# A change to a kernel

A Trainium2 kernel in Tile for eight cores. Each change is traced through the code before it is run; then its result is given, and at the end why.

## The inputs

From the reference program:

~~~python
kernel_name = 'mk_adj_preln_d2_adj_r2_103d2d'
_drawn_inputs = setup_float32
def setup_float32(seed: int=0):
    np.random.seed(seed)
    _w = jnp.asarray
    def _rec_inputs():
        import jax
        import jax.numpy as jnp
        _gk = jax.random.key(0)
        x = -0.000929 + 1 * jax.random.normal(jax.random.fold_in(_gk, 1), (4096, 128), jnp.float32)
        _w = (1.0 + jnp.arange(4096, dtype=jnp.float32)) ** (-0.5)
        _w = _w / _w.mean()
        _pij = jnp.clip(0.000976562 * _w[:, None] * _w[None, :], 0.0, 1.0)
        _a = jax.random.uniform(jax.random.fold_in(_gk, 2), (4096, 4096)) < _pij
        _a = jnp.logical_or(_a, jnp.eye(4096, dtype=bool))
        _af = _a.astype(jnp.float32)
        adj = _af
        return (x, adj)
    x, adj = _rec_inputs()
    def _L0_gnn_setup():
        import jax, jax.numpy as jnp
        import numpy as np
        N = 4096
        D = 128
        EDGE_P = 0.005
        key = jax.random.key(0)
        kx, ka, kb = jax.random.split(key, 3)
        x = jax.random.normal(kx, (N, D), dtype=jnp.float32)
        adj = (jax.random.uniform(ka, (N, N)) < EDGE_P).astype(jnp.float32)
        adj = jnp.maximum(adj, jnp.eye(N, dtype=jnp.float32))
        beta = jax.random.uniform(kb, (1,), dtype=jnp.float32)
        return {'x': x, 'adj': adj, 'beta': beta}
    _L0_gnn_all = _L0_gnn_setup()
    _L0_gnn_in = {k: v for k, v in _L0_gnn_all.items() if k in ('beta',)}
    del _L0_gnn_all
    def _L1_gnn_setup():
        import jax, jax.numpy as jnp
        import numpy as np
        key = jax.random.key(0)
        k1, k2, k3, k4 = jax.random.split(key, 4)
        n, in_dim, out_dim = (8192, 128, 128)
        h = jax.random.normal(k1, (n, in_dim), dtype=jnp.float32)
        adj = jax.random.uniform(k2, (n, n), dtype=jnp.float32)
        W_self = jax.random.normal(k3, (in_dim, out_dim), dtype=jnp.float32) * (1.0 / np.sqrt(in_dim))
        W_neigh = jax.random.normal(k4, (in_dim, out_dim), dtype=jnp.float32) * (1.0 / np.sqrt(in_dim))
        return {'h': h, 'adj': adj, 'W_self': W_self, 'W_neigh': W_neigh}
    _L1_gnn_all = _L1_gnn_setup()
    _L1_gnn_in = {k: v for k, v in _L1_gnn_all.items() if k in ('W_self', 'W_neigh')}
    del _L1_gnn_all
    return {'x': x, 'adj': adj, 'L0_gnn_beta': _L0_gnn_in['beta'], 'L1_gnn_W_self': _L1_gnn_in['W_self'], 'L1_gnn_W_neigh': _L1_gnn_in['W_neigh']}
def setup_float32(seed=0):
    import zlib
    import numpy as np
    out = dict(_drawn_inputs(seed))
    spreads = {}
    factors = {}
    for name, (base, spread) in spreads.items():
        noise = np.random.default_rng([zlib.crc32(name.encode()), seed]).standard_normal(out[name].shape)
        drawn = base * np.exp(spread * noise) if base else spread * noise
        out[name] = jnp.asarray(drawn.astype(out[name].dtype))
    for name, factor in factors.items():
        out[name] = (out[name] * factor).astype(out[name].dtype)
    return out
def setup_inputs():
    return {k: jnp.asarray(v).astype(jnp.bfloat16) for k, v in setup_float32(0).items()}
~~~

## The kernel

This version passes the check below.

~~~python
from concourse import mybir
import concourse.bass as bass
from concourse.masks import make_identity
A = mybir.ActivationFunctionType
O = mybir.AluOpType
E = mybir.EngineType
BF = mybir.dt.bfloat16
F32 = mybir.dt.float32
I32 = mybir.dt.int32
BETA_SAFE = 30.0
ORDER = """
T.0.0 S.1:A S.0:B T.0.1 X.1 S.5:D S.2:C X.0 M.1:dve S.3:A X.2 S.6:B M.0:pool X.3 PV.1 M.2:dve X.5 S.11:A
M.3:pool PV.0 X.6 S.7:D T.1.1 X.11 S.8:B PV.2 X.7 T.1.0 PV.3 S.4:A X.8 ri.0 M.7:dve M.6:pool S.12:D X.4 x1.0
S.10:B M.5:dve PV.7 X.12 st.0 PV.5 ag.0 z1.0 M.4:pool T.2.0 S.9:A X.10 tp.0:D PV.6 zt.0:act T.2.1 S.13:B X.9
gp.0:D rs.0 X.13 PV.4 T.3.0 S.14:A M.8:pool g.0:act S.15:B ri.1 X.14 M.11:dve gs.0:D x1.1 PV.11 X.15 M.10:dve
bc.0 M.14.0:pool st.1 PV.8 M.9:dve PV.10 ag.1 T.3.1 rs.1 PV.9 L.1.0.0 M.12.0:pool L.1.0.1 z1.1 M.14.1:dve
L.0.0.0 tp.1:B L.0.0.1 M.12.1:dve zt.1:act PV.14 M.15.1:dve M.13.1:pool ri.2 M.15.0:dve gp.1:B PV.12 g.1:act
x1.2 M.13.0:dve PV.15 bc.1 st.2 base.0 PV.13 ag.2 z1.2 rs.2 L.2.0.0 ri.3 L.2.0.1 x1.3 tp.2:B L.3.0.0 st.3
zt.2:act L.3.0.1 ag.3 L.2.1.0 z1.3 rs.3 gp.2:D L.2.1.1 g.2:dve tp.3:B L.3.1.0 zt.3:dve L.3.1.1 bc.2 gs.2:D
gp.3:B L.1.1.0 base.2 g.3:act L.1.1.1 L.0.1.0 bc.3 L.0.1.1 gs.3:D gs.1:B base.3 L.0.2.0 base.1 L.1.2.0 L.0.2.1
L.1.2.1 L.0.3.0 L.0.3.1 L.1.3.0 rd.0 L.1.3.1 f.0 L.2.2.0 rd.1 L.2.2.1 send.0 L.2.3.0 f.1 L.2.3.1 send.1 L.3.2.0
rd.2 L.3.2.1 f.2 L.3.3.0 L.3.3.1 send.2 rd.3 f.3 send.3
""".split()
def input_shard_spec():
    rows = (("core_a", "core_b", "hbm"), None)
    return {"x": rows, "adj": rows}
def kernel(tc, ins, outs):
    nc = tc.nc
    x, adj, beta = ins["x"], ins["adj"], ins["L0_gnn_beta"]
    wself, wneigh = ins["L1_gnn_W_self"], ins["L1_gnn_W_neigh"]
    out = outs[0]
    groups = [list(range(8))]
    xv = x.rearrange("(p s) d -> p s d", s=4)
    av = adj.rearrange("(kp j s) (kq c) -> s kq j kp c", kp=4, j=32, s=4, kq=4)
    ov = out.rearrange("(r p b t) d -> b p r (t d)", r=8, p=128, b=2, t=2)
    with tc.sbuf_pool(name="const", bufs=1) as cp, \
            tc.psum_pool(name="psum", bufs=1) as pp:
        def ct(shape, dt, name):
            return cp.tile(shape, dt, name=name)
        def bank(shape, dt, place, name):
            return pp.tile(shape, dt, name=name, offset=2048 * (2 * "ABCD".index(place[0]) + int(place[1])))
        def scores(tile):
            return bank([128, 2, 512], F32, tile + "0", "scores")
        xo = ct([128, 4, 128], BF, "xo")
        ident = ct([128, 128], BF, "ident")
        ws, wn = ct([128, 128], BF, "ws"), ct([128, 128], BF, "wn")
        bt, btf = ct([128, 1], BF, "bt"), ct([128, 1], F32, "btf")
        araw = [ct([128, 4, 1024], BF, f"araw{s}") for s in range(4)]
        aT = [ct([128, 8, 2, 128, 2], BF, f"aT{s}") for s in range(4)]
        es = [ct([128, 4, 128, 2], BF, f"e{i}") for i in range(16)]
        pts = [ct([128, 4, 128, 2], BF, f"pt{i}") for i in range(16)]
        mine_h = [ct([128, 2, 130], BF, f"mine_h{b}") for b in range(2)]
        mine_t = [ct([128, 128], BF, f"mine_t{s}") for s in range(4)]
        hq = ct([128, 4, 128], BF, "hq")
        every_h = [ct([128, 8, 2, 130], BF, f"every_h{b}") for b in range(2)]
        every_t = [ct([128, 8, 128], BF, f"every_t{s}") for s in range(4)]
        mine_g = [ct([128, 130], BF, f"mine_g{s}") for s in range(4)]
        every_g = [ct([128, 8, 130], BF, f"every_g{s}") for s in range(4)]
        mine_f = [ct([128, 128], BF, f"mine_f{s}") for s in range(4)]
        every_f = [ct([128, 8, 2, 128], BF, f"every_f{b}") for b in range(2)]
        again_g = [ct([128, 8, 128], BF, f"again_g{s}") for s in range(4)]
        again_f = [ct([128, 8, 128], BF, f"again_f{s}") for s in range(4)]
        st = ct([128, 4, 6], F32, "st")
        mv = ct([128, 4, 2], F32, "mv")
        z0 = ct([128, 4, 128], BF, "z0")
        sq = ct([128, 4, 128], BF, "sq")
        s2 = ct([128, 4], F32, "s2")
        rn = ct([128, 4], F32, "rn")
        rh = ct([128, 4], F32, "rh")
        hn = ct([128, 4, 128], BF, "hn")
        junk = ct([128, 512], BF, "junk")
        tiny, neghalf = ct([128, 2], F32, "tiny"), ct([128, 1], F32, "neghalf")
        je = ct([128, 1], F32, "je")
        bsq, flag = ct([128, 1], F32, "bsq"), ct([128, 1], I32, "flag")
        nc.vector.memset(junk[:], 0.0)
        nc.vector.memset(je[:], 0.0)
        with tc.collective(replica_groups=groups, sems=16,
                           shared_outs=[t[:] for t in every_h + every_t + every_g + every_f + again_g + again_f]) as cc, \
                tc.manual_schedule(engines={E.PE, E.Activation, E.DVE, E.Pool, E.SP}):
            def bcast(dst, src, k, pat, **sizes):
                cc.remote_dma_broadcast_einops(dst[:], src[:], remote_sem=cc.sems[k], repeat=pat, sizes=sizes or None)
                cc.wait_inc(cc.sems[k], 16, acquire=[dst[:]])
                return cc.last_trigger
            def load_adj(s, kq, kp0=0, kp1=4):
                return nc.sync.dma_start(
                    out=araw[s][kq * 32:(kq + 1) * 32, kp0:kp1],
                    in_=av[s, kq, :, kp0:kp1])
            def behind(load, trigger):
                tc.add_manual_dep(load.ins, trigger.ins.name,
                                  mybir.DependencyInfo(mybir.DependencyClass.Sync, mybir.DependencyReason.DATA),
                                  reason="order of transfers")
            nc.scalar.dma_start(out=bt[:], in_=beta[:].partition_broadcast(128))
            nc.sync.dma_start(out=xo[:], in_=xv)
            for kq in range(4):
                load_adj(0, kq)
            load_adj(1, 0)
            nc.sync.dma_start(out=wn[:], in_=wneigh[:, :])
            nc.sync.dma_start(out=ws[:], in_=wself[:, :])
            nc.scalar.activation(je[:], je[:], A.Sqrt)
            make_identity(nc, ident[:])
            nc.gpsimd.memset(tiny[:, 0:1], 1e-12)
            nc.gpsimd.memset(tiny[:, 1:2], 1e-5)
            nc.gpsimd.memset(neghalf[:], -0.5)
            for b in range(2):
                nc.gpsimd.memset(mine_h[b][:, :, 128:130], 1.0)
            for s in range(4):
                nc.gpsimd.memset(mine_g[s][:, 128:130], 1.0)
            def warmup(n):
                warm = scores("A")
                for i in range(n):
                    nc.tensor.matmul(warm[:, i % 2, :], junk[:, 0:128], junk[:], start=True, stop=True)
            def stat(s):
                nc.vector.bn_stats(st[:, s, :], xo[:, s, :])
            def aggr(s):
                nc.vector.bn_aggr(mv[:, s, :], st[:, s, :])
            def zero(s):
                nc.vector.tensor_scalar(z0[:, s, :], xo[:, s, :], mv[:, s, 0:1], 0.0, op0=O.subtract, op1=O.max)
            def square(s):
                nc.scalar.activation(sq[:, s, :], z0[:, s, :], A.Square, accum_out=s2[:, s:s + 1])
            def ssum(s0, s1):
                nc.vector.scalar_tensor_tensor(rn[:, s0:s1], mv[:, s0:s1, 1], 1e-7, s2[:, s0:s1],
                                               op0=O.mult, op1=O.add)
            def root(s0, s1):
                nc.scalar.activation(rn[:, s0:s1], rn[:, s0:s1], A.Sqrt, bias=tiny[:, 0:1])
            def recip(s0, s1):
                nc.vector.reciprocal(rn[:, s0:s1], rn[:, s0:s1])
            tps = [bank([128, 128], BF, ("C0", "D0", "C1", "D1")[s], "tps") for s in range(4)]
            def norm(s):
                scaled = nc.vector.tensor_scalar(hn[:, s, :], z0[:, s, :], rn[:, s:s + 1], None, op0=O.mult)
                nc.tensor.transpose(tps[s][:], hn[:, s, :], ident[:])
                return scaled
            def give(s):
                nc.vector.tensor_copy(mine_t[s][:], tps[s][:])
                return bcast(every_t[s], mine_t[s], s, "R p f -> S p R f")
            def value(s, eng):
                return eng.tensor_scalar(mine_h[s // 2][:, s % 2, 0:128], z0[:, s, :], rh[:, s:s + 1], None, op0=O.mult)
            def query(s):
                nc.scalar.activation(hq[:, s], mine_t[s][:], A.Copy, scale=btf[:, 0:1])
            stat(0), stat(1), aggr(0), aggr(1), zero(0), zero(1)
            square(0), square(1)
            stat(2), stat(3)
            ssum(0, 1), root(0, 1)
            aggr(2), aggr(3)
            ssum(1, 2), root(1, 2)
            zero(2)
            nc.vector.tensor_copy(btf[:], bt[:])
            recip(0, 1)
            zero(3)
            square(2), square(3)
            warmup(11)
            norm(0)
            recip(1, 2), norm(1)
            ssum(2, 4), root(2, 4)
            give(0)
            give(1)
            nc.scalar.activation(rh[:], mv[:, :, 1], A.Sqrt, bias=tiny[:, 1:2])
            query(0)
            warmup(3)
            query(1)
            nc.scalar.activation(je[:], je[:], A.Exp)
            recip(2, 4), norm(2)
            nc.vector.reciprocal(rh[:], rh[:])
            last_hn = norm(3)
            value(0, nc.vector)
            give(2)
            value(1, nc.vector)
            give(3)
            warmup(4)
            query(2), query(3)
            nc.gpsimd.tensor_tensor(bsq[:], btf[:], btf[:], op=O.mult)
            nc.gpsimd.tensor_scalar(flag[:], bsq[:], BETA_SAFE * BETA_SAFE, None, op0=O.is_gt)
            bcast(every_h[0], mine_h[0], 4, "R (j a) t f -> S (R j) a t f", a=8)
            behind(load_adj(1, 1), last_hn)
            load_adj(1, 2), load_adj(1, 3)
            value(2, nc.gpsimd)
            behind(load_adj(2, 0), value(3, nc.gpsimd))
            bcast(every_h[1], mine_h[1], 5, "R (j a) t f -> S (R j) a t f", a=8)
            for kq in range(1, 4):
                load_adj(2, kq)
            for hf in range(2):
                for kq in range(4):
                    load_adj(3, kq, 2 * hf, 2 * hf + 2)
            def T(s, hf):
                nc.vector.transpose(
                    aT[s][:].rearrange("p r b q t -> p (r b) (q t)").bitcast(F32).rearrange(
                        "p m (kp j) -> p kp m j", j=32)[:, 2 * hf:2 * hf + 2],
                    araw[s][:, 2 * hf:2 * hf + 2, :].bitcast(F32).rearrange("p kp (j m) -> p kp m j", m=16))
            sps, accs, agg = {}, {}, {}
            keys_t = [every_t[s][:].rearrange("d r (j a) -> d a (r j)", a=8) for s in range(4)]
            def S(i, tile):
                s, c = divmod(i, 4)
                b, r0 = c // 2, (c % 2) * 4
                sps[i] = sp = scores(tile)[:].rearrange("p a (m t q) -> p (a m) t q", t=2, q=128)
                for rr in range(4):
                    for par in range(2):
                        nc.tensor.matmul(sp[:, rr, par, :], keys_t[2 * b + par][:, r0 + rr], hq[:, s, :],
                                         start=True, stop=True)
            def X(i):
                nc.scalar.activation(es[i][:].rearrange("p m q t -> p m t q"), sps[i], A.Exp)
            def M(i, *where):
                *hf, eng = where
                q0, q1 = (64 * hf[0], 64 * hf[0] + 64) if hf else (0, 128)
                s, c = divmod(i, 4)
                b, r0 = c // 2, (c % 2) * 4
                eng.tensor_tensor(pts[i][:, :, q0:q1], es[i][:, :, q0:q1], aT[s][:, r0:r0 + 4, b, q0:q1], op=O.mult)
            done = [0] * 4
            def PV(i):
                s, c = divmod(i, 4)
                b, r0 = c // 2, (c % 2) * 4
                if s not in accs:
                    accs[s] = bank([128, 129], F32, f"C{s % 2}", "acc")
                for rr in range(4):
                    for par in range(2):
                        nc.tensor.matmul(accs[s][:], pts[i][:, rr, :, par], every_h[b][:, r0 + rr, par, 0:129],
                                         start=(done[s] == 0), stop=(done[s] == 31))
                        done[s] += 1
            ri = [ct([128, 1], F32, f"ri{s}") for s in range(4)]
            x1 = [ct([128, 128], F32, f"x1_{s}") for s in range(4)]
            st1 = [ct([128, 6], F32, f"st1_{s}") for s in range(4)]
            mv1 = [ct([128, 2], F32, f"mv1_{s}") for s in range(4)]
            z1 = [ct([128, 128], BF, f"z1_{s}") for s in range(4)]
            z1t = [ct([128, 128], BF, f"z1t_{s}") for s in range(4)]
            rs = [ct([128, 1], F32, f"rs{s}") for s in range(4)]
            base = [ct([128, 128], F32, f"base{s}") for s in range(4)]
            rd = [ct([128, 1], F32, f"rd{s}") for s in range(4)]
            tp1, gp, gs = {}, {}, {}
            summed = [0] * 4
            def flip(s, tile):
                tp1[s] = bank([128, 128], BF, tile + "0", "tp1")
                nc.tensor.transpose(tp1[s][:], z1[s][:], ident[:])
            def project(dst, s, w, tile):
                dst[s] = bank([128, 128], F32, tile + "0", "proj")
                nc.tensor.matmul(dst[s][:], z1t[s][:], w[:], start=True, stop=True)
            def evac(s, eng):
                if eng is nc.scalar:
                    eng.copy(z1t[s][:], tp1[s][:])
                else:
                    eng.tensor_copy(z1t[s][:], tp1[s][:])
            def scale_g(s, eng):
                if eng is nc.scalar:
                    eng.activation(mine_g[s][:, 0:128], gp[s][:], A.Copy, scale=rs[s][:, 0:1])
                else:
                    eng.tensor_scalar(mine_g[s][:, 0:128], gp[s][:], rs[s][:, 0:1], None, op0=O.mult)
            def power(s):
                nc.gpsimd.tensor_scalar(rs[s][:], mv1[s][:, 1:2], 1e-5, None, op0=O.add)
                nc.gpsimd.tensor_tensor(rs[s][:], rs[s][:], neghalf[:], op=O.pow)
            def L1(s, sl, hf):
                if s not in agg:
                    agg[s] = bank([128, 129], F32, ("D1", "A0", "A1", "B1")[s], "agg")
                for r in range(4 * hf, 4 * hf + 4):
                    nc.tensor.matmul(agg[s][:], aT[s][:, r, sl // 2, :, sl % 2], every_g[sl][:, r, 0:129],
                                     start=(summed[s] == 0), stop=(summed[s] == 31))
                    summed[s] += 1
            V = nc.vector
            engines = {"dve": V, "pool": nc.gpsimd, "act": nc.scalar}
            def x_one(s):
                V.scalar_tensor_tensor(x1[s][:], accs[s][:, 0:128], ri[s][:, 0:1], xo[:, s, :], op0=O.mult, op1=O.add)
            def z_one(s):
                V.tensor_scalar(z1[s][:], x1[s][:], mv1[s][:, 0:1], 0.0, op0=O.subtract, op1=O.max)
            def own_part(s):
                V.scalar_tensor_tensor(base[s][:], gs[s][:], rs[s][:, 0:1], x1[s][:], op0=O.mult, op1=O.add)
            def degree(s):
                V.tensor_scalar(rd[s][:], agg[s][:, 128:129], 1.0, None, op0=O.max)
                V.reciprocal(rd[s][:], rd[s][:])
            def final(s):
                V.scalar_tensor_tensor(mine_f[s][:], agg[s][:, 0:128], rd[s][:, 0:1], base[s][:], op0=O.mult, op1=O.add)
            def send(s):
                dst = every_f[s // 2][:, :, s % 2, :]
                cc.remote_dma_broadcast_einops(dst, mine_f[s][:], remote_sem=cc.sems[10 + s], repeat="R p f -> S p R f")
                cc.wait_inc(cc.sems[10 + s], 16, acquire=[dst])
            steps = {
                "T": T, "S": S, "X": X, "PV": PV, "L": L1, "M": M,
                "ri": lambda s: V.reciprocal(ri[s][:], accs[s][:, 128:129]),
                "x1": x_one,
                "st": lambda s: V.bn_stats(st1[s][:], x1[s][:]),
                "ag": lambda s: V.bn_aggr(mv1[s][:], st1[s][:]),
                "z1": z_one, "rs": power, "tp": flip, "zt": evac,
                "gp": lambda s, tile: project(gp, s, wn, tile),
                "g": scale_g,
                "bc": lambda s: bcast(every_g[s], mine_g[s], 6 + s, "R (j a) f -> S (R j) a f", a=8),
                "gs": lambda s, tile: project(gs, s, ws, tile),
                "base": own_part, "rd": degree, "f": final, "send": send,
            }
            def shifted():
                rows = adj.rearrange("(p s) n -> s p n", s=4)
                anat = araw[0][:].rearrange("p a c -> p (a c)")
                sm = [araw[1 + h][:].rearrange("p a c -> p (a c)").bitcast(F32) for h in range(2)]
                pq = araw[3][:].rearrange("p a c -> p (a c)")
                turned = [pts[i][:].rearrange("p m q t -> p (m q t)").rearrange("p (r q) -> p r q", q=128)
                          for i in range(4)]
                zt, zq = ct([128, 128], BF, "zt"), ct([128, 128], BF, "zq")
                mx, den, col = ct([128, 2], F32, "mx"), ct([128, 2], F32, "den"), ct([128, 1], F32, "col")
                res = [ct([128, 128], F32, f"res{s}") for s in range(4)]
                own_g = [ct([128, 128], BF, f"own_g{s}") for s in range(4)]
                own_f = [ct([128, 128], BF, f"own_f{s}") for s in range(4)]
                def weigh(acc, src, rhs):
                    for k in range(4):
                        tp = bank([128, 8, 128], BF, "D0", "turn")
                        for r in range(8):
                            nc.tensor.transpose(tp[:, r, :], src[:, k, r], ident[:])
                        V.tensor_copy(turned[k], tp[:])
                        for r in range(8):
                            nc.tensor.matmul(acc[:], turned[k][:, r, :], rhs(k, r),
                                             start=(k == 0 and r == 0), stop=(k == 3 and r == 7))
                for s in range(4):
                    nc.sync.dma_start(out=anat, in_=rows[s])
                    for h in range(2):
                        V.tensor_scalar(sm[h].rearrange("q (k m) -> q k m", k=2),
                                        anat.rearrange("q (m k) -> q k m", k=4)[:, 2 * h:2 * h + 2],
                                        1.0, 1e9, op0=O.subtract, op1=O.mult)
                    for k in range(4):
                        ps = scores("AB"[k % 2])
                        for i in range(2):
                            nc.tensor.matmul(ps[:, i, :], hq[:, s],
                                             every_t[k][:, 4 * i:4 * i + 4, :].rearrange("p r d -> p (r d)"),
                                             start=True, stop=True)
                        part = sm[k // 2][:, 1024 * (k % 2):1024 * (k % 2) + 1024]
                        V.tensor_tensor(part, part, ps[:].rearrange("p i c -> p (i c)"), op=O.add)
                    for h in range(2):
                        V.tensor_reduce(mx[:, h:h + 1], sm[h], axis=mybir.AxisListType.X, op=O.max)
                    V.tensor_tensor(col[:], mx[:, 0:1], mx[:, 1:2], op=O.max)
                    V.tensor_scalar(col[:], col[:], -1.0, None, op0=O.mult)
                    for h in range(2):
                        nc.scalar.activation(pq[:, 2048 * h:2048 * h + 2048], sm[h], A.Exp, bias=col[:, 0:1],
                                             accum_out=den[:, h:h + 1])
                    att = bank([128, 128], F32, "C0", "att")
                    weigh(att, pq.rearrange("q (k m a) -> q k a m", k=4, a=8),
                          lambda k, r: every_h[k // 2][:, r, k % 2, 0:128])
                    V.tensor_tensor(col[:], den[:, 0:1], den[:, 1:2], op=O.add)
                    V.reciprocal(col[:], col[:])
                    V.scalar_tensor_tensor(res[s][:], att[:], col[:, 0:1], xo[:, s, :], op0=O.mult, op1=O.add)
                    V.bn_stats(st1[0][:], res[s][:])
                    V.bn_aggr(mv1[0][:], st1[0][:])
                    nc.scalar.activation(rs[0][:], mv1[0][:, 1:2], A.Sqrt, bias=tiny[:, 1:2])
                    V.reciprocal(rs[0][:], rs[0][:])
                    V.tensor_scalar(zt[:], res[s][:], mv1[0][:, 0:1], 0.0, op0=O.subtract, op1=O.max)
                    V.tensor_scalar(zt[:], zt[:], rs[0][:, 0:1], None, op0=O.mult)
                    tz = bank([128, 128], BF, "D0", "tz")
                    nc.tensor.transpose(tz[:], zt[:], ident[:])
                    V.tensor_copy(zq[:], tz[:])
                    both = bank([128, 2, 128], F32, "C1", "both")
                    nc.tensor.matmul(both[:, 0], zq[:], wn[:], start=True, stop=True)
                    nc.tensor.matmul(both[:, 1], zq[:], ws[:], start=True, stop=True)
                    V.tensor_copy(own_g[s][:], both[:, 0])
                    V.tensor_tensor(res[s][:], both[:, 1], res[s][:], op=O.add)
                    cc.remote_dma_broadcast_einops(again_g[s][:], own_g[s][:], remote_sem=cc.sems[14],
                                                   repeat="R (j a) f -> S (R j) a f", sizes={"a": 8})
                cc.wait_inc(cc.sems[14], 64, acquire=[t[:] for t in again_g])
                for s in range(4):
                    nc.sync.dma_start(out=anat, in_=rows[s])
                    V.tensor_reduce(col[:], anat, axis=mybir.AxisListType.X, op=O.add)
                    V.tensor_scalar(col[:], col[:], 1.0, None, op0=O.max)
                    V.reciprocal(col[:], col[:])
                    total = bank([128, 128], F32, "C0", "total")
                    weigh(total, anat.rearrange("q (m a k) -> q k a m", a=8, k=4), lambda k, r: again_g[k][:, r, :])
                    V.scalar_tensor_tensor(own_f[s][:], total[:], col[:, 0:1], res[s][:], op0=O.mult, op1=O.add)
                    cc.remote_dma_broadcast_einops(again_f[s][:], own_f[s][:], remote_sem=cc.sems[15],
                                                   repeat="R p f -> S p R f")
                cc.wait_inc(cc.sems[15], 64, acquire=[t[:] for t in again_f])
                for s in range(4):
                    nc.scalar.copy(every_f[s // 2][:, :, s % 2, :], again_f[s][:])
            for word in ORDER:
                step, *place = word.split(":")
                name, *at = step.split(".")
                steps[name](*map(int, at), *(engines.get(e, e) for e in place))
            unsafe = nc.values_load(flag[0:1, 0:1], engines=[E.PE, E.Activation, E.DVE, E.Pool, E.SP], min_val=0, max_val=1)
            with tc.If(unsafe > 0):
                shifted()
            for b in range(2):
                nc.sync.dma_start(out=ov[b], in_=every_f[b][:].rearrange("p r t d -> p r (t d)"))
~~~

## The check

Each version is built for the chip and then run in the instruction-level simulator with its race detector on. The run must end, and the outputs must be finite and agree with the reference within bounds. A version can fail by a data race, a semaphore race, a deadlock, NaN or inf, wrong values, a read of memory that it has not written, or a refusal by the build. The simulator fills memory that was never written with NaN and refuses most reads of bytes that still belong to an earlier tile. Tile gives a tile its slot at its first write; tiles of one tag take their slots in the order in which the code first writes them, while other ready work may be reordered; a deadlock over slots is found when the kernel is built.

## Change 1, to the kernel above

~~~diff
--- before.py
+++ after.py
@@ -9,17 +9,17 @@
 I32 = mybir.dt.int32
 BETA_SAFE = 30.0
 ORDER = """
-T.0.0 S.1:A S.0:B T.0.1 X.1 S.5:D S.2:C X.0 M.1:dve S.3:A X.2 S.6:B M.0:pool X.3 PV.1 M.2:dve X.5 S.11:A
-M.3:pool PV.0 X.6 S.7:D T.1.1 X.11 S.8:B PV.2 X.7 T.1.0 PV.3 S.4:A X.8 ri.0 M.7:dve M.6:pool S.12:D X.4 x1.0
-S.10:B M.5:dve PV.7 X.12 st.0 PV.5 ag.0 z1.0 M.4:pool T.2.0 S.9:A X.10 tp.0:D PV.6 zt.0:act T.2.1 S.13:B X.9
-gp.0:D rs.0 X.13 PV.4 T.3.0 S.14:A M.8:pool g.0:act S.15:B ri.1 X.14 M.11:dve gs.0:D x1.1 PV.11 X.15 M.10:dve
-bc.0 M.14.0:pool st.1 PV.8 M.9:dve PV.10 ag.1 T.3.1 rs.1 PV.9 L.1.0.0 M.12.0:pool L.1.0.1 z1.1 M.14.1:dve
-L.0.0.0 tp.1:B L.0.0.1 M.12.1:dve zt.1:act PV.14 M.15.1:dve M.13.1:pool ri.2 M.15.0:dve gp.1:B PV.12 g.1:act
-x1.2 M.13.0:dve PV.15 bc.1 st.2 base.0 PV.13 ag.2 z1.2 rs.2 L.2.0.0 ri.3 L.2.0.1 x1.3 tp.2:B L.3.0.0 st.3
-zt.2:act L.3.0.1 ag.3 L.2.1.0 z1.3 rs.3 gp.2:D L.2.1.1 g.2:dve tp.3:B L.3.1.0 zt.3:dve L.3.1.1 bc.2 gs.2:D
-gp.3:B L.1.1.0 base.2 g.3:act L.1.1.1 L.0.1.0 bc.3 L.0.1.1 gs.3:D gs.1:B base.3 L.0.2.0 base.1 L.1.2.0 L.0.2.1
-L.1.2.1 L.0.3.0 L.0.3.1 L.1.3.0 rd.0 L.1.3.1 f.0 L.2.2.0 rd.1 L.2.2.1 send.0 L.2.3.0 f.1 L.2.3.1 send.1 L.3.2.0
-rd.2 L.3.2.1 f.2 L.3.3.0 L.3.3.1 send.2 rd.3 f.3 send.3
+T.0.0 S.1:A T.0.1 S.0:B X.1 S.4:D S.2:C X.0 M.1:dve S.5:A X.4 S.6:B M.0:dve X.5 S.7:D X.2 T.1.0 S.3:A X.6 PV.1
+M.2:dve PV.0 T.1.1 X.3 S.10:B PV.2 X.7 M.3:dve M.5:pool S.13:A M.6:dve X.10 PV.3 M.4:dve S.15:D X.13 ri.0 S.11:B
+x1.0 M.7:pool PV.4 st.0 X.15 ag.0 S.8:A z1.0 T.2.1 X.11 PV.5 tp.0:D PV.6 zt.0:act rs.0 T.2.0 X.8 PV.7 gp.0:D
+S.9:B g.0:act ri.1 T.3.0 S.12:A M.10:pool X.9 gs.0:D x1.1 X.12 M.11:dve S.14:B st.1 X.14 bc.0 PV.11 M.8:dve
+M.9:pool PV.10 ag.1 T.3.1 PV.8 L.0.0.0 z1.1 L.2.0.0 M.14.1:dve M.12.0:pool L.0.0.1 M.14.0:dve tp.1:B PV.9
+zt.1:act M.12.1:dve M.13.1:dve PV.14 rs.1 M.13.0:dve gp.1:B PV.12 M.15.0:dve ri.2 M.15.1:dve PV.13 g.1:act x1.2
+base.0 PV.15 bc.1 st.2 L.3.0.0 ag.2 ri.3 z1.2 L.3.0.1 rs.2 x1.3 L.1.0.0 tp.2:B st.3 L.1.0.1 zt.2:act gs.1:D
+L.1.1.0 ag.3 base.1 gp.2:B rs.3 L.2.0.1 z1.3 g.2:act L.2.1.0 tp.3:D L.2.1.1 bc.2 zt.3:act gs.2:B L.1.1.1 base.2
+gp.3:D L.0.1.0 g.3:dve L.0.1.1 L.3.1.0 bc.3 gs.3:B L.3.1.1 base.3 L.1.2.0 L.1.2.1 L.2.2.0 L.0.2.0 L.0.2.1
+L.1.3.0 L.1.3.1 L.0.3.0 rd.1 L.0.3.1 f.1 L.2.2.1 rd.0 L.2.3.0 send.1 L.2.3.1 f.0 L.3.2.0 rd.2 send.0 L.3.2.1 f.2
+L.3.3.0 L.3.3.1 send.2 rd.3 f.3 send.3
 """.split()
 def input_shard_spec():
     rows = (("core_a", "core_b", "hbm"), None)
@@ -94,8 +94,6 @@
             for kq in range(4):
                 load_adj(0, kq)
             load_adj(1, 0)
-            nc.sync.dma_start(out=wn[:], in_=wneigh[:, :])
-            nc.sync.dma_start(out=ws[:], in_=wself[:, :])
             nc.scalar.activation(je[:], je[:], A.Sqrt)
             make_identity(nc, ident[:])
             nc.gpsimd.memset(tiny[:, 0:1], 1e-12)
@@ -147,36 +145,36 @@
             recip(0, 1)
             zero(3)
             square(2), square(3)
-            warmup(11)
+            warmup(10)
             norm(0)
             recip(1, 2), norm(1)
             ssum(2, 4), root(2, 4)
             give(0)
             give(1)
             nc.scalar.activation(rh[:], mv[:, :, 1], A.Sqrt, bias=tiny[:, 1:2])
-            query(0)
+            nc.scalar.activation(je[:], je[:], A.Exp)
             warmup(3)
-            query(1)
-            nc.scalar.activation(je[:], je[:], A.Exp)
+            query(0), query(1)
             recip(2, 4), norm(2)
             nc.vector.reciprocal(rh[:], rh[:])
-            last_hn = norm(3)
-            value(0, nc.vector)
+            norm(3)
+            behind(load_adj(1, 1), value(0, nc.vector))
+            load_adj(1, 2), load_adj(1, 3)
             give(2)
             value(1, nc.vector)
             give(3)
+            query(2), query(3)
             warmup(4)
-            query(2), query(3)
+            value(2, nc.gpsimd)
+            behind(load_adj(2, 0), value(3, nc.gpsimd))
+            bcast(every_h[0], mine_h[0], 4, "R (j a) t f -> S (R j) a t f", a=8)
+            bcast(every_h[1], mine_h[1], 5, "R (j a) t f -> S (R j) a t f", a=8)
             nc.gpsimd.tensor_tensor(bsq[:], btf[:], btf[:], op=O.mult)
             nc.gpsimd.tensor_scalar(flag[:], bsq[:], BETA_SAFE * BETA_SAFE, None, op0=O.is_gt)
-            bcast(every_h[0], mine_h[0], 4, "R (j a) t f -> S (R j) a t f", a=8)
-            behind(load_adj(1, 1), last_hn)
-            load_adj(1, 2), load_adj(1, 3)
-            value(2, nc.gpsimd)
-            behind(load_adj(2, 0), value(3, nc.gpsimd))
-            bcast(every_h[1], mine_h[1], 5, "R (j a) t f -> S (R j) a t f", a=8)
             for kq in range(1, 4):
                 load_adj(2, kq)
+            nc.sync.dma_start(out=wn[:], in_=wneigh[:, :])
+            nc.sync.dma_start(out=ws[:], in_=wself[:, :])
             for hf in range(2):
                 for kq in range(4):
                     load_adj(3, kq, 2 * hf, 2 * hf + 2)
~~~

### Trace

**Step 1. The hunks.**
- Hunk 1 replaces ORDER. It changes the sequence of S, X, M, PV, T and L steps, the engines of some M, zt and g steps, and the banks that scores, tp1 and proj tiles land in.
- Hunk 2 removes the early loads of `wn` and `ws` on the SP queue.
- Hunk 3 makes the first warmup 10 matmuls and moves the Exp on `je` ahead of `query(0)`. It puts `load_adj(1, 1)` behind `value(0, nc.vector)` in place of `last_hn`, and moves `query(2), query(3)`. Both every_h broadcasts (sems 4 and 5) now follow value(3), with `bsq` and `flag` after them. `wn` and `ws` load between araw2 and araw3.

**Step 2. Is ORDER complete?** S: 1, 0, 4, 2, 5, 6, 7, 3, 10, 13, 15, 11, 8, 9, 12, 14, all sixteen. X covers the same sixteen, and all eight T halves are there. PV: 1, 0, 2, 3, 4, 5, 6, 7, 11, 10, 8, 9, 14, 12, 13, 15. M is whole for 0 to 11 and has both halves for 12 to 15. L for s=0 is 0.0, 0.1, 1.0, 1.1, 2.0, 2.1, 3.0, 3.1; s=1, 2 and 3 also have eight each. Eight calls of four matmuls give `summed` 0 to 31, so start and stop fall on the first and last. The same holds for `done`: four PV of eight.

**Step 3. Does each M find its mask and exponentials?** T writes the kp slice `2 * hf:2 * hf + 2` of 32 q each, so T.s.0 gives q 0–63 and T.s.1 gives q 64–127, as M splits them.
- First: M.1 follows X.1, T.0.0 and T.0.1.
- Middle: M.5 on Pool follows X.5 and T.1.1; M.10 follows X.10, T.2.1 and T.2.0, whose swapped order does no harm.
- Last: M.14.1 follows T.3.1, M.12.0 follows T.3.0, and M.15.1 follows X.15.

Each PV comes after its M. PV.13 has M.13.1 and M.13.0 before it, PV.15 both halves of M.15, and PV.9 the Pool M.9. M on Pool touches only `es`, `aT` and `pts`, all SBUF, so it stays off PSUM.

**Step 4. Can a scores tile overwrite one not yet read?** Each takes two banks.
- A (0, 1): S.1, S.5 after X.1, S.3 after X.5, S.13 after X.3, S.8 after X.13, S.12 after X.8.
- B (2, 3): S.0, S.6 after X.0, S.10 after X.6, S.11 after X.10, S.9 after X.11, S.14 after X.9.
- D (6, 7): S.4, S.7 after X.4, S.15 after X.7.
- C (4, 5): only S.2, with X.2 before PV.1.

The `tps` tiles in C and D are last read by the gives, which all precede ORDER. Every wait for a bank therefore points back at an instruction written earlier.

**Step 5. The small PSUM tiles.**
- acc0 opens C0 at PV.1. acc2 opens it at PV.11, after ri.0 and x1.0. acc3 opens C1 at PV.14, after ri.1 and x1.1.
- agg0 opens D1 at L.0.0.0, after X.15. agg2 opens A1 at L.2.0.0 and agg1 opens A0 at L.1.0.0, both after X.12. agg3 opens B1 at L.3.0.0, after X.14.
- D0: tp.0, zt.0, gp.0, g.0, gs.0, base.0, gs.1, base.1, tp.3, zt.3, gp.3, g.3.
- B0: tp.1, zt.1, gp.1, g.1, tp.2, zt.2, gp.2, g.2, gs.2, base.2, gs.3, base.3.

Does any start=True clear bits of an open sum? The Trainium skill's PSUM page says that such a matmul clears the bits of the whole 2 KiB bank on the quadrants written. The open aggregates sit in D1, A0, A1 and B1 while tp1 and proj use only D0 and B0, and no S is written after S.14. No open sum shares a bank.

**Step 6. Does a later stage read too soon?** ri.0 follows PV.1, 0, 2, 3; ri.1 follows PV.7; ri.2 follows PV.9; ri.3 follows PV.15. rs.0 comes before g.0, and rs.1 after zt.1 but before g.1. rs.2 precedes g.2, and rs.3 precedes g.3. z1.3 follows ag.3, and tp.3 follows z1.3. bc.0 precedes L.0.0.0, bc.1 precedes L.1.1.0, bc.2 precedes L.1.2.0 and bc.3 precedes L.1.3.0. rd.1 follows L.1.3.1, rd.0 follows L.0.3.1, rd.2 follows L.2.3.1 and rd.3 follows L.3.3.1; each f has its base and rd.

send.1 now precedes send.0. They use `cc.sems[10 + s]`, so 11 and 10 stay separate, and they write different `s % 2` slices of every_f[0]. No increment can meet the other's wait.

g.2 and zt.3 on ScalarE take `activation` with Copy and `copy`; g.3 on VectorE takes `tensor_scalar`. All read PSUM and write SBUF, which both engines may do.

**Step 7. Are `wn` and `ws` written before they are read?** Their loads are still written before the ORDER loop, into the same tiles. The first readers are gp.0 and gs.0 on PE, so the read depends on the load. On SP they stand behind load_adj(2, 0), which waits for value(3).

**Step 8. Can the forward dependencies hang?** In `behind(load_adj(1, 1), value(0, nc.vector))` the load is created before its trigger. `behind(load_adj(2, 0), value(3, nc.gpsimd))` in the version before has the same shape, so the builder takes it. As for the cycle: value(0) needs z0, rh and mv, which come from `xo`, loaded at the head of SP. The DVE work before it also needs `bt`, loaded on the ScalarE queue. Nothing there needs a load at or after load_adj(1, 1). value(3) needs rh and z0 as well; Pool work before it does not read araw. If the edge ran the other way, value(0) would wait for a load with no wait of its own, and still no cycle would arise.

**Step 9. The moved broadcasts and ScalarE work.** mine_h[0] is filled by value(0) and value(1), mine_h[1] by value(2) and value(3), and the ones columns by the early memsets; all precede both broadcasts. Sems 4 and 5 keep one broadcast and one 16-count wait each. The engine that carries the trigger is not printed; in the printed order each core triggers before it waits, and every core runs the same order. query(0) follows give(0) and the copy of `btf`; query(2) and query(3) follow give(2) and give(3). Exp on `je` takes 0, so it is finite. `flag` is still written long before `values_load`. `last_hn` has no reader left.

**Step 10. Numbers.** Only the order of fp32 sums in PSUM changes, and halved M steps write the same products. Ten warmups into A have no reader.

**Step 11. Forecast.** Every producer precedes its consumer in the code, each bank reuse follows the last reader, and the two forward waits close no cycle. The riskiest new access is L.2.0.0 opening A1, closed by X.12 standing earlier in ORDER. The riskiest new wait is load_adj(1, 1) on value(0), closed by `xo` and `bt` being loaded ahead of it. The remaining doubt is the unprinted queue of the broadcasts. The version is expected to pass.

Verdict before the run: it passes the check (chance of passing: 88 in 100).

### Result

The version passed the check.

## Why change 1 passed

A near version read memory that it had not written, or went out of bounds:

~~~text
concourse.bass_interp.WorkerFailure: Worker process crashed during simulation: 1 (exit code 1), 2 (exit code 1), 3 (exit code 1), 4 (exit code 1), 5 (exit code 1), 6 (exit code 1), 7 (exit code 1), 8 (exit code 1)
Worker 1 raised RuntimeError: Attempt to read data for sbuf tensor mine_t2_150 (id: 56) accessed memory that's uninitialized
(The other workers' errors are in this exception's `raised`, and on stderr.)
~~~

From that version to this one:

~~~diff
--- before.py
+++ after.py
@@ -155,5 +155,5 @@
             nc.scalar.activation(je[:], je[:], A.Exp)
             warmup(3)
-            query(0), query(1), query(2), query(3)
+            query(0), query(1)
             recip(2, 4), norm(2)
             nc.vector.reciprocal(rh[:], rh[:])
@@ -164,4 +164,5 @@
             value(1, nc.vector)
             give(3)
+            query(2), query(3)
             warmup(4)
             value(2, nc.gpsimd)
~~~

The place that the near version got wrong was the moved `query` block. `query(s)` runs `nc.scalar.activation(hq[:, s], mine_t[s][:], A.Copy, scale=btf[:, 0:1])`, and the only writer of `mine_t[s]` is the `tensor_copy` from `tps[s]` in `give(s)`. Here `query(0), query(1)` stand after `give(0)` and `give(1)`, and `query(2), query(3)` stand after `give(2)` and `give(3)`, so each read has its write before it in the code.

The near version put all four queries on the early line, ahead of `norm(2)` and therefore ahead of `give(2)`. At that point no write of `mine_t[2]` had been traced for the read to depend on. The message names a read of uninitialized `mine_t2_150`; it does not name the instruction, but the reader is `query(2)`, since the only other read of that tile, the broadcast in `give(2)`, stands after the copy. `query(3)` had the same defect on `mine_t[3]`, which the printed message does not name.

The rule is that a read must come after the write of its bytes in the code. It comes from the code and the message: the dependency follows what was already written, and a later `give(2)` cannot serve an earlier read. The other reorderings also passed the simulator. The version was not run on a chip.

The trace in hindsight. Step 9 decided it with "query(2) and query(3) follow give(2) and give(3)", the order whose reversal broke the near version. Step 11 instead named L.2.0.0 opening A1 as the riskiest access; the near version's failure shows that the query reads were another weak place. A recount agrees: sixteen each of S, X and PV, eight T halves, eight L per row tile, each S and small tile after its bank's last reader. The pass settles, for the simulator, the doubt over the unprinted broadcast queue and the forward wait on value(0). Step 8 rested partly on the builder accepting the same shape of `behind` earlier.

To carry over. When calls that read per-index tiles are regrouped in a hand-ordered schedule, check for each index that the call writing that tile stands earlier in the code; here `give(s)` must precede `query(s)` for s = 0 to 3.
